# Mask storage and ordering in the Vector engine's batched edge-selection step

A Trainium2 kernel in raw Bass, reviewed for correctness before it was run.

## The reference

~~~python
import numpy as np
import jax
import jax.numpy as jnp
def _softmax(x, axis=-1):
    return jax.nn.softmax(x, axis=axis)
def _gelu(x):
    return jax.nn.gelu(x, approximate=True)
def _silu(x):
    return jax.nn.silu(x)
def _sigmoid(x):
    return jax.nn.sigmoid(x)
def _layernorm(x, axis=-1, eps=1e-05):
    m = jnp.mean(x, axis=axis, keepdims=True)
    v = jnp.var(x, axis=axis, keepdims=True)
    return (x - m) / jnp.sqrt(v + eps)
def _scatter_add(tgt, idx, src, axis=0):
    return tgt.at[idx].add(src)
def _segment_sum(src, seg, n):
    return jax.ops.segment_sum(src, seg, n)
kernel_name = 'mk_gnn_preln_d2_gnn_r8_6b447d'
def setup_inputs(seed: int=0):
    np.random.seed(seed)
    _w = jnp.asarray
    def _rec_inputs():
        import jax
        import jax.numpy as jnp
        _gk = jax.random.key(seed)
        x = -6.415e-05 + 1 * jax.random.normal(jax.random.fold_in(_gk, 1), (1250, 512), jnp.float32)
        src = jax.random.randint(jax.random.fold_in(_gk, 2), (40000,), 0, 1250, jnp.int32)
        dst = jnp.minimum((1250 * jax.random.uniform(jax.random.fold_in(_gk, 3), (40000,)) ** 2.0).astype(jnp.int32), 9999)
        _o = jnp.argsort(dst, stable=True)
        src = src[_o]
        dst = dst[_o]
        edge_type_32 = jax.random.randint(jax.random.fold_in(_gk, 13), (40000,), 0, 32, jnp.int32)
        edge_weight1 = jax.random.uniform(jax.random.fold_in(_gk, 14), (40000, 1), jnp.float32, 0.0, 0.999996)
        return (x, src, dst, edge_type_32, edge_weight1)
    x, src, dst, edge_type_32, edge_weight1 = _rec_inputs()
    def _L0_gnn_setup():
        import jax, jax.numpy as jnp
        import numpy as np
        N_NODES = 2500
        N_EDGES = 40000
        IN_FEAT = 512
        OUT_FEAT = 512
        NUM_RELS = 32
        NUM_BASES = 8
        key = jax.random.key(seed)
        ks = jax.random.split(key, 8)
        x = jax.random.normal(ks[0], (N_NODES, IN_FEAT), dtype=jnp.float32)
        bases = jax.random.normal(ks[1], (NUM_BASES, IN_FEAT, OUT_FEAT), dtype=jnp.float32) * (1.0 / np.sqrt(IN_FEAT))
        w_comp = jax.random.normal(ks[2], (NUM_RELS, NUM_BASES), dtype=jnp.float32) * (1.0 / np.sqrt(NUM_BASES))
        h_bias = jnp.zeros((OUT_FEAT,), dtype=jnp.float32)
        norm = jax.random.uniform(ks[3], (N_EDGES, 1), dtype=jnp.float32)
        src = jax.random.randint(ks[4], (N_EDGES,), 0, N_NODES, dtype=jnp.int32)
        dst = jax.random.randint(ks[5], (N_EDGES,), 0, N_NODES, dtype=jnp.int32)
        etype = jnp.sort(jax.random.randint(ks[6], (N_EDGES,), 0, NUM_RELS, dtype=jnp.int32))
        return {'x': x, 'bases': bases, 'w_comp': w_comp, 'h_bias': h_bias, 'norm': norm, 'src': src, 'dst': dst, 'etype': etype}
    _L0_gnn_all = _L0_gnn_setup()
    _L0_gnn_in = {k: v for k, v in _L0_gnn_all.items() if k in ('bases', 'w_comp', 'h_bias')}
    del _L0_gnn_all
    def _L1_gnn_setup():
        import jax, jax.numpy as jnp
        import numpy as np
        N_NODES = 6250
        N_EDGES = 50000
        IN_DIM = 512
        OUT_DIM = 512
        key = jax.random.key(seed)
        k1, k2, k3, k4 = jax.random.split(key, 4)
        x = jax.random.normal(k1, (N_NODES, IN_DIM), dtype=jnp.float32)
        edge_index = jax.random.randint(k2, (2, N_EDGES), 0, N_NODES, dtype=jnp.int64)
        W = jax.random.normal(k3, (OUT_DIM, IN_DIM), dtype=jnp.float32) / np.sqrt(IN_DIM)
        b = jax.random.normal(k4, (OUT_DIM,), dtype=jnp.float32) * 0.01
        return {'x': x, 'edge_index': edge_index, 'W': W, 'b': b}
    _L1_gnn_all = _L1_gnn_setup()
    _L1_gnn_in = {k: v for k, v in _L1_gnn_all.items() if k in ('W', 'b')}
    del _L1_gnn_all
    return {'x': x, 'src': src, 'dst': dst, 'edge_type_32': edge_type_32, 'edge_weight1': edge_weight1, 'L0_gnn_bases': _L0_gnn_in['bases'], 'L0_gnn_w_comp': _L0_gnn_in['w_comp'], 'L0_gnn_h_bias': _L0_gnn_in['h_bias'], 'L1_gnn_W': _L1_gnn_in['W'], 'L1_gnn_b': _L1_gnn_in['b']}
def reference(x, src, dst, edge_type_32, edge_weight1, L0_gnn_bases, L0_gnn_w_comp, L0_gnn_h_bias, L1_gnn_W, L1_gnn_b):
    import jax
    import jax.numpy as jnp
    def _L0_gnn_ref(x, bases, w_comp, h_bias, norm, src, dst, etype):
        import jax, jax.numpy as jnp
        import numpy as np
        N_NODES = 2500
        N_EDGES = 40000
        IN_FEAT = 512
        OUT_FEAT = 512
        NUM_RELS = 32
        NUM_BASES = 8
        n_nodes = x.shape[0]
        weight = jnp.einsum('rb,bio->rio', w_comp, bases)
        h_rel = jnp.einsum('ni,rio->rno', x, weight)
        msg = h_rel[etype, src] * norm
        out = jax.ops.segment_sum(msg, dst, num_segments=n_nodes)
        out = out + h_bias
        return out
    def _L1_gnn_ref(x, edge_index, W, b):
        import jax, jax.numpy as jnp
        import numpy as np
        N_NODES = 6250
        N_EDGES = 50000
        IN_DIM = 512
        OUT_DIM = 512
        n = x.shape[0]
        loops = jnp.arange(n, dtype=edge_index.dtype)
        row = jnp.concatenate([edge_index[0], loops])
        col = jnp.concatenate([edge_index[1], loops])
        deg = jax.ops.segment_sum(jnp.ones(row.shape[0], dtype=x.dtype), row, num_segments=n)
        dis = jax.lax.rsqrt(deg)
        norm = dis[row] * dis[col]
        h = x @ W.T + b
        out = jax.ops.segment_sum(norm[:, None] * h[row], col, num_segments=n)
        return jax.nn.relu(out)
    edge_index = jnp.stack([src, dst])
    h = jnp.maximum(_layernorm(x, axis=-1), 0.0)
    x = x + _L0_gnn_ref(h, L0_gnn_bases, L0_gnn_w_comp, L0_gnn_h_bias, edge_weight1, src, dst, edge_type_32)
    h = jnp.maximum(_layernorm(x, axis=-1), 0.0)
    x = x + _L1_gnn_ref(h, edge_index, L1_gnn_W, L1_gnn_b)
    return x
_drawn_inputs = setup_inputs
def setup_inputs(seed=0):
    import zlib
    import numpy as np
    out = dict(_drawn_inputs(seed))
    spreads = {'L0_gnn_h_bias': (0.0, 0.269)}
    factors = {'L1_gnn_b': 8.0}
    for name, (base, spread) in spreads.items():
        noise = np.random.default_rng([zlib.crc32(name.encode()), seed]).standard_normal(out[name].shape)
        drawn = base * np.exp(spread * noise) if base else spread * noise
        out[name] = jnp.asarray(drawn.astype(out[name].dtype))
    for name, factor in factors.items():
        out[name] = (out[name] * factor).astype(out[name].dtype)
    return out
~~~

## The kernel before

This version failed with a data race:

~~~text
RaceCondition: Single-core race (core 0)
WRITE(PS) without proper synchronization with prior op READ(PS) which is DVE instruction #158, but this WRITE is only synchronized with DVE instructions through #156.
Prior Instruction I-3055 : DVE TensorTensor wait:S[s_mask]>=1 out=[dt.float32@sel_set:[[1248, 128], [104, 4], [1, 64]]] in=[dt.float32@PS_set+3712:[[4096, 128], [13, 4], [0, 8], [1, 8]], dt.float32@val_set:[[2688, 128], [1, 32], [0, 8]]] op=AluOpType.mult  update:S[s_sel]++1
Current Instruction I-3057 : DVE TensorTensor wait:S[s_val]>=1 out=[dt.float32@PS_set+3712:[[4096, 128], [13, 4], [1, 8]]] in=[dt.float32@PS_set+3584:[[4096, 128], [0, 4], [1, 8]], dt.float32@dloc_set+4:[[336, 128], [1, 4], [0, 8]]] op=AluOpType.is_equal  update:S[s_mask]++1
~~~

Parts that the change does not touch are left out, as marked.

~~~python
import concourse.bass as bass
from concourse import mybir
from contextlib import ExitStack
import math
def gnn_kernel(nc, x, src, dst, etype, ew, bases, w_comp, h_bias, W1, b1, out):
    f32, bf16, f16, f8 = mybir.dt.float32, mybir.dt.bfloat16, mybir.dt.float16, mybir.dt.float8e5
    i32, u32, u16 = mybir.dt.int32, mybir.dt.uint32, mybir.dt.uint16
    ALU = mybir.AluOpType
    ACT = mybir.ActivationFunctionType
    AX = mybir.AxisListType
    P = 128
    N, D = x.shape
    E = src.shape[0]
    R, NB = w_comp.shape
    FT = D // P
    NT = -(-N // P)
    ROWS = [min(P, N - P * i) for i in range(NT)]
    EP, EC = 125, E // 125
    assert EP * EC == E
    PAD_DST = float(1 << 20)
    EPS = 1e-5
    HUP = 2.0 ** 11
    ZDOWN = 2.0 ** -29
    FAC = 4096.0
    TN = 64
    HA = NT // 2
    PORDER = [2, 9, 3, 8, 4, 0, 7, 1, 6, 5]
    TORDER = [2 * p + h for p in PORDER for h in range(2)]
    NTI = 2 * NT
# ... lines 30 to 32 left out
    SLOTS = [-(-int(E * share(i) + 2.0 * math.sqrt(E * share(i) * (1 - share(i)))) // P) for i in TORDER]
    WIN = [min(TN, 3 + math.ceil(1.2 * P * 2 * math.sqrt(N * min(TN * (i + 1), N)) / E)) for i in TORDER]
    S0 = [sum(SLOTS[:r]) for r in range(NTI)]
    SL = sum(SLOTS)
    LAST = [S0[r] + SLOTS[r] - 1 for r in range(NTI)]
    TILE_AT = [r for r in range(NTI) for _ in range(SLOTS[r])]
    C0 = -(-SL // P)
    SLP = C0 * P
    REP = 14
    WMAX = max(WIN)
    UN = 8
    ROW = 2 * D + P // 2
    BQ = 4
    BATCHES = [(s, min(BQ, S0[r] + SLOTS[r] - s), r) for r in range(NTI) for s in range(S0[r], S0[r] + SLOTS[r], BQ)]
    BATCH_AT = [n for n, (s, k, r) in enumerate(BATCHES) for _ in range(k)]
    SRING = 3
    VB = 8
    VN = SLP // VB
    NVAL = -(-SL // VB)
    VEARLY = 3
    SLV = NVAL * VB
    rec_d = nc.dram_tensor("edge_records", [E + P, 4], f32, kind="Internal").ap()
    tab0_d = nc.dram_tensor("rows_layer0", [N, ROW], f16, kind="Internal").ap()
    xbase_d = nc.dram_tensor("x_base", [N, D], f32, kind="Internal").ap()
    x1_d = nc.dram_tensor("x_layer1", [N, D], f32, kind="Internal").ap()
    cext_d = nc.dram_tensor("counts_any_order", [2, P, NT * N], f16, kind="Internal").ap()
    ctx = ExitStack()
    with ctx:
        def sb(name, shape, dt):
            return ctx.enter_context(nc.sbuf_tensor(name, shape, dt))
        def sem(name):
            return ctx.enter_context(nc.semaphore(name))
# ... lines 65 to 74 left out
        C = room_c[:, :].bitcast(f16).rearrange("p (a d) -> p a d", a=NT)
# ... lines 76 to 89 left out
        slots = sb("slots", [1, SLV], i32)
        sel = sb("sel", [P, SRING, BQ, NB * WMAX], f32)
        sel_parts = sel[:, :, :, :].rearrange("p r k c -> p (r k c)").bitcast(f16).rearrange(
            "p (r k c n) -> p r k c n", r=SRING, k=BQ, n=2)
        oh_ad = sb("oh_ad", [P, SRING, BQ, HA * WMAX], bf16)
        oh_t = sb("oh_t", [P, 2, VB // 4, P], bf16)
        val_f = sb("val_f", [P, 2, VB, NB], f32)
# ... lines 97 to 115 left out
        SQ_EW, SQ_WC, SQ_W, SQ_B, SQ_BASE, NSQ = 0, 1, 2, 3, 4, 4 + NB
# ... lines 117 to 120 left out
        SC_V, SC_W, SC_U, SC_BASE, NSC = range(5)
# ... lines 122 to 138 left out
        TZ = 6
# ... lines 140 to 176 left out
        PS = ctx.enter_context(nc.psum_tensor("PS", [P, 8, D], f32))
        CB, PB, MB, IB = 4, 5, 6, 7
        iota_n = PS[:, IB, 0:P]
        def table_of(i):
            return table_z[0:ROWS[i], i, :, :] if i < TZ else table_c[0:ROWS[i], i - TZ, :, :]
        def zbank(f):
            return PS[:, f, :].rearrange("p (b n) -> p b n", n=TN)
        NV = 16
        STEPS = [[] for _ in range(SL + NV)]
        PROD = [[] for _ in range(SL + NV)]
        NM = 3 * NB * FT
        SQ_AT, SC_AT, BS_AT, WT_AT = 2, 18, 20, 29
# ... lines 189 to 225 left out
        VEND = max(s for s, ss in enumerate(STEPS) if ss or PROD[s]) + 1
        SHARED = []
# ... lines 228 to 284 left out
        s_mask = sem("s_mask")
        s_sel = sem("s_sel")
        s_hi = sem("s_hi")
        s_lo = sem("s_lo")
# ... lines 289 to 363 left out
        UHOME = {PORDER[q]: (zt_words[0][:, D * q:D * (q + 1)] if q < 8 else
# ... lines 365 to 392 left out
        FBANK = [(0, 1, 2, 3, 4, 5, 6, 7)[j % 8] for j in range(NT)]
        BEGUN = 5
# ... lines 395 to 661 left out
        def _(dve):
# ... lines 663 to 687 left out
                v.tensor_scalar(oh_lt[:, r, :], ga, float(i), None, ALU.is_lt).then_inc(s_ohlt, 1)
            dve.wait_ge(s_enxt, 32)
            link(v.tensor_tensor(viol, e_dst, e_nxt, ALU.is_gt))
            v.reduce_sum(viol_s, viol, AX.X)
            dve.wait_ge(s_iota, 4)
            for c in range(C0):
                last = v.tensor_scalar(v3[:, c:c + 1], part_f[:, :], float(P * c), None, ALU.add)
            link(last)
            link(v.tensor_tensor(steps, v3.unsqueeze(2).to_broadcast([P, C0, NTI]),
                                 start_v.unsqueeze(1).to_broadcast([P, C0, NTI]), ALU.is_ge))
            link(v.tensor_tensor(prod, steps, d_base.unsqueeze(1).to_broadcast([P, C0, NTI]), ALU.mult))
            link(v.reduce_sum(base_p, prod, AX.X))
            link(v.tensor_tensor(prod, steps, d_win.unsqueeze(1).to_broadcast([P, C0, NTI]), ALU.mult))
            link(v.reduce_sum(win_p, prod, AX.X))
            dve.wait_ge(s_wc, 64)
            link(v.tensor_scalar(blk_i, part_i, R.bit_length() - 1, None, ALU.logical_shift_right))
            link(v.tensor_copy(blk, blk_i))
            link(v.scalar_tensor_tensor(rel[:, :], blk, -float(R), part_f[:, :], ALU.mult, ALU.add))
            link(v.tensor_scalar(wbm, iota_f[:, 0:4], blk, None, ALU.is_equal))
            link(v.tensor_tensor(wblk, wc.unsqueeze(1).to_broadcast([P, 4, NB]),
                                 wbm.unsqueeze(2).to_broadcast([P, 4, NB]), ALU.mult))
            for s in range(3):
                part = wparts[:, s, :].rearrange("p (t b) -> p t b", b=NB)
                if s < 2:
                    link(v.tensor_copy(part, wblk))
                    link(v.tensor_tensor(wblk, wblk, part, ALU.subtract))
                else:
                    v.tensor_copy(part, wblk).then_inc(s_wparts, 1)
            dve.wait_ge(s_cntmm, 1)
            link(v.reduce_sum(cnt_v, PS[:, 0, 0:NTI * 20].rearrange("p (r c) -> p r c", c=20), AX.X))
            link(v.scalar_tensor_tensor(a_v, start_v, -float(P), cnt_v, ALU.mult, ALU.add))
            v.tensor_copy(d_v[:, 0:1], a_v[:, 0:1])
            link(v.tensor_tensor(d_v[:, 1:NTI], a_v[:, 1:NTI], a_v[:, 0:NTI - 1], ALU.subtract))
            link(v.tensor_tensor(prod, steps, d_v.unsqueeze(1).to_broadcast([P, C0, NTI]), ALU.mult))
            link(v.reduce_sum(off_f, prod, AX.X))
            link(v.scalar_tensor_tensor(off_f, v3, float(P), off_f, ALU.mult, ALU.add))
            link(v.tensor_scalar(off_f, off_f, float(E), 0.0, ALU.min, ALU.max))
            v.tensor_copy(offs, off_f).then_inc(s_offs, 1)
            def moments0(i):
                r = ROWS[i]
                dve.wait_ge(s_xin[i], 16)
                link(v.bn_stats(stats[0:r, :], x_in[0:r, i, :]))
                link(v.bn_aggr(mv[0:r, i, :], stats[0:r, :]))
            for i in range(NT):
                moments0(i)
            v.memset(stats[:, :], 0.0).then_inc(s_stat0, 1)
            dve.wait_ge(s_padr, 16 * C0)
            v.tensor_copy(low_f, padr[:, :, 0, 1])
            link(v.tensor_tensor(w_f, padr[:, :, 0, 1], base_p, ALU.subtract))
            link(v.tensor_scalar(bw_f, win_p, -1.0, float(TN), ALU.mult, ALU.add))
            link(v.tensor_tensor(w_f, w_f, bw_f, ALU.min))
            link(v.tensor_scalar(w_f, w_f, 0.0, None, ALU.max))
            link(v.tensor_tensor(bw_f, base_p, w_f, ALU.add))
            for c in range(C0):
                v.tensor_scalar(padr[:, c, :, 1], padr[:, c, :, 1], bw_f[:, c:c + 1], None, ALU.subtract).then_inc(s_loc, 1)
            for c in range(C0):
                v.tensor_copy(typ16[:, c, :], padr[:, c, :, 2]).then_inc(s_loc, 1)
            dve.wait_ge(s_sd0, 1)
            link(v.reciprocal(rstd[:, :], rstd[:, :]))
            v.scalar_tensor_tensor(nmr[:, :], mv[:, :, 0], -1.0, rstd[:, :], ALU.mult, ALU.mult).then_inc(s_nmr0, 1)
            def low(i):
                dve.wait_ge(s_h0hi, i + 1)
                t = table_of(i)
                v.tensor_tensor(t[:, 1, :], x_in[0:ROWS[i], i, :], t[:, 0, :], ALU.subtract).then_inc(s_h0lo, 1)
            dve.wait_ge(s_slotmm, 1)
            v.tensor_copy(slots[0:1, :], PS[0:1, CB, 0:SLV]).then_inc(s_slots, 1)
            v.tensor_copy(row_f, PS[0:1, PB, 0:SLP])
            dve.wait_ge(s_tr, 3)
            v.tensor_copy(dloc[:, :], PS[:, 1, 0:SLV])
            v.tensor_copy(srcs[:, :], PS[:, 2, 0:SLV])
            link(v.tensor_copy(wtT[:, :], PS[:, 3, 0:SLV]))
            link(v.tensor_tensor(valid, dloc[:, :], win_c, ALU.is_lt))
            link(v.reduce_sum(have, valid[:, 0:SL], AX.X))
            link(v.tensor_scalar(have, have, -float(E) / P, None, ALU.add))
            v.tensor_tensor(same[:, 0:SL - REP], row_f[:, REP:SL], row_f[:, 0:SL - REP], ALU.is_equal)
            link(v.tensor_scalar(tile_s, srcs[:, :], P.bit_length() - 1, None, ALU.logical_shift_right))
            v.reduce_sum(same[:, SL:SL + 1], same[:, 0:SL - REP], AX.X).then_inc(s_have, 1)
            low(0)
            link(v.tensor_copy(tile_f, tile_s))
            link(v.tensor_scalar(code[:, :], tile_f, HA - 0.5, -float(HA), ALU.is_gt, ALU.mult))
            low(1)
            link(v.tensor_tensor(tile_f, tile_f, code[:, :], ALU.add))
            link(v.tensor_tensor(tile_f, tile_f, win_c, ALU.mult))
            low(2)
            link(v.tensor_tensor(code[:, :], tile_f, dloc[:, :], ALU.add))
            dve.wait_ge(s_okmm, 1)
            link(v.tensor_scalar(ok3, PS[:, 0, 0:3], 0.0, None, ALU.is_equal))
            link(v.tensor_reduce(ok, ok3, AX.X, ALU.min))
            v.tensor_scalar(flag[0:1, :], ok[0:1, :], -1.0, 1.0, ALU.mult, ALU.add).then_inc(s_flag, 1)
            link(v.tensor_scalar(valid, valid, ok, None, ALU.mult))
            v.scalar_tensor_tensor(dloc[:, :], dloc[:, :], 1.0, valid, ALU.add, ALU.mult)
            v.scalar_tensor_tensor(code[:, :], code[:, :], 1.0, valid, ALU.add, ALU.mult).then_inc(s_cols, 1)
            low(3)
            def largest(n):
                dve.wait_ge(s_sqt[n], 1)
                bank = PB if n == 0 else MB
                link(v.tensor_reduce(sq_max[0:NSQ, :], PS[0:NSQ, bank, 0:P], AX.X, ALU.max))
                v.tensor_scalar(sq_diag[0:NSQ, :], ident[0:NSQ, 0:NSQ], sq_max[0:NSQ, :], None, ALU.mult).then_inc(s_sqd[n], 1)
                dve.wait_ge(s_sqall[n], 1)
                link(v.tensor_copy(sq_all[:, :], PS[:, bank, 0:NSQ]))
            def powers(lo, hi):
                bd, he, sc, us = (t[:, lo:hi] for t in (bound, half_e, scale_i, unscale_i))
                link(v.tensor_scalar(bd, bd, 1e-36, 1e36, ALU.max, ALU.min))
                link(v.tensor_scalar(he, bd.bitcast(i32), 23, None, ALU.logical_shift_right))
                link(v.tensor_scalar(he, he, 3.0, None, ALU.add))
                link(v.tensor_scalar(he, he, 1, None, ALU.logical_shift_right))
                v.tensor_scalar(sc, he, -1.0, 127.0 + 79.0, ALU.mult, ALU.add)
                link(v.tensor_scalar(us, he, 127.0 - 79.0, None, ALU.add))
                v.tensor_scalar(sc, sc, 23, None, ALU.logical_shift_left)
                link(v.tensor_scalar(us, us, 23, None, ALU.logical_shift_left))
            HH = 1.001 * D
            largest(0)
            link(v.tensor_scalar(bound[:, SC_V:SC_V + 1], sq_all[:, SQ_EW:SQ_EW + 1], sq_all[:, SQ_WC:SQ_WC + 1], None, ALU.mult))
            powers(SC_V, SC_V + 1)
            link(v.tensor_scalar(wtT[:, :], wtT[:, :], scale[:, SC_V:SC_V + 1], None, ALU.mult))
            for i in range(4, NT):
                low(i)
            def one_hot_types(k):
                dve.wait_ge(s_types, k + 1)
                if k >= 2:
                    dve.wait_ge(s_look, k - 1)
                v.tensor_scalar(oh_t[:, k % 2, :, :].rearrange("p j e -> p (j e)"), PS[:, MB, 0:VB // 4 * P], rel[:, :], None,
                                ALU.is_equal).then_inc(s_oht, 1)
            def values(k):
                dve.wait_ge(s_look, k + 1)
                v.tensor_tensor(val_f[:, k % 2, :, :], PS[:, MB, 0:VB * NB].rearrange("p (t b) -> p t b", b=NB),
                                wtT[:, VB * k:VB * (k + 1)].unsqueeze(2).to_broadcast([P, VB, NB]),
                                ALU.mult).then_inc(s_valf, 1)
                hi, lo = (val_parts[:, VB * k:VB * (k + 1), :, s] for s in (1, 0))
                dve.wait_ge(s_valhi, k + 1)
                v.tensor_tensor(lo, val_f[:, k % 2, :, :], hi, ALU.subtract).then_inc(s_val, 1)
            for k in range(VEARLY):
                one_hot_types(k)
                values(k)
            dve.wait_ge(s_flag, 1)
            any_order = dve.value_load(flag[0:1, 0:1], min_val=0, max_val=1)
            with dve.If(any_order > 0):
                for h in range(2):
                    v.tensor_scalar(any_own[:, h:h + 1], part_f[:, :], 1.0 - TN * h, None, ALU.add)
                dve.wait_ge(s_tab0, 16 * 2 * NT)
                dve.wait_ge(s_val, VEARLY)
                v.memset(any_c, 0)
                v.memset(any_x[:, :, :], 0.0).then_inc(s_any_m, 1)
                dve.wait_ge(s_any_m, 1)
                with dve.Fori(0, EC) as j:
                    def column(t):
                        return t[:, bass.ds(j, 1)]
                    v.tensor_copy(any_src, column(e_src)).then_inc(s_any_v, 1)
                    v.tensor_copy(any_typ, column(e_typ)).then_inc(s_any_v, 1)
                    v.tensor_copy(any_srcf, column(e_src)).then_inc(s_any_v, 1)
                    v.tensor_copy(any_dstf, column(e_dst)).then_inc(s_any_v, 1)
                    v.tensor_scalar(any_w, column(e_wt), 1.0 / HUP, None, ALU.mult).then_inc(s_any_v, 1)
                    dve.wait_ge(s_any_g, (j + 1) * 32)
                    dve.wait_ge(s_any_v, j * 8 + 5)
                    v.tensor_scalar(any_val, any_wc, any_w, None, ALU.mult).then_inc(s_any_v, 1)
                    v.tensor_tensor(any_h, gath[0:EP, 0, 0:D], gath[0:EP, 0, D:2 * D], ALU.add).then_inc(s_any_v, 1)
                    for i in range(NT):
                        v.tensor_scalar(any_s[:, i, :], iota_f[0:EP, :], float(P * i), any_srcf, ALU.add, ALU.is_equal)
                        last = v.tensor_scalar(any_d[:, i, :], iota_f[0:EP, :], float(P * i), any_dstf, ALU.add, ALU.is_equal)
                    last.then_inc(s_any_v, 1)
                    dve.wait_ge(s_any_v, j * 8 + 8)
                    for h in range(2):
                        if h:
                            dve.wait_ge(s_any_z, j * 2 + 1)
                        v.scalar_tensor_tensor(
                            any_sel, iota_n[0:EP, 0:TN].unsqueeze(1).to_broadcast([EP, NB, TN]), any_own[0:EP, h:h + 1],
                            any_val.unsqueeze(2).to_broadcast([EP, NB, TN]), ALU.is_equal, ALU.mult).then_inc(s_any_sel, 1)
                    for i in range(NT):
                        r = ROWS[i]
                        dve.wait_ge(s_any_x, j * NT + (i + 1))
                        v.tensor_tensor(any_x[0:r, i, :], PS[0:r, MB, :], any_x[0:r, i, :], ALU.add).then_inc(s_any_xa, 1)
                    for i in range(NT):
                        dve.wait_ge(s_any_c, j * NT + (i + 1))
                        v.tensor_tensor(any_c[:, i, :], PS[:, 0:3, :].rearrange("p k n -> p (k n)")[:, 0:N], any_c[:, i, :],
                                        ALU.add).then_inc(s_any_ca, 1)
                    dve.wait_ge(s_any_xa, j * NT + NT)
                    dve.wait_ge(s_any_ca, j * NT + NT)
                v.reduce_sum(any_deg, any_c, AX.X).then_inc(s_any_xi, 1)
                dve.wait_ge(s_any_xi, 1)
                v.tensor_copy(deg[:, :], any_deg)
                for i in range(NT):
                    r = ROWS[i]
                    dve.wait_ge(s_any_out, 16 * (2 * i + 1))
                    v.tensor_tensor(any_x[0:r, i, :], x_row[0:r, :], any_x[0:r, i, :], ALU.add).then_inc(s_any_fin, 1)
                for i in range(NT):
                    if i:
                        dve.wait_ge(s_any_out, 16 * (2 * NT + 2 * i))
                    v.tensor_copy(any_stage, any_c[:, i, :]).then_inc(s_any_fin, 1)
                    dve.wait_ge(s_any_out, 16 * (2 * NT + 2 * i + 1))
                    dve.wait_ge(s_any_fin, NT + 2 * i + 1)
                    v.tensor_tensor(any_stage, any_c[:, i, :], any_stage, ALU.subtract).then_inc(s_any_fin, 1)
                dve.wait_ge(s_any_out, 16 * 4 * NT)
            v.memset(sq_max[:, :], 0.0).then_inc(s_go, 1)
            def select(n):
                s, k, r = BATCHES[n]
                w = WIN[r]
                there = n % SRING
                if n >= SRING:
                    before = BATCHES[n - SRING]
                    dve.wait_ge(s_used, before[0] + before[1])
                mask = PS[:, IB, P:P + BQ * WMAX].rearrange("p (k d) -> p k d", k=BQ)[:, 0:k, 0:w]
                v.tensor_tensor(mask, iota_n[:, 0:w].unsqueeze(1).to_broadcast([P, k, w]),
                                dloc[:, s:s + k].unsqueeze(2).to_broadcast([P, k, w]), ALU.is_equal).then_inc(s_mask, 1)
                v.tensor_tensor(oh_ad[:, there, 0:k, 0:HA * w],
                                iota_n[:, 0:HA * w].unsqueeze(1).to_broadcast([P, k, HA * w]),
                                code[:, s:s + k].unsqueeze(2).to_broadcast([P, k, HA * w]), ALU.is_equal)
                dve.wait_ge(s_mask, n + 1)
                v.tensor_tensor(sel[:, there, 0:k, 0:NB * w].rearrange("p k (b d) -> p k b d", b=NB),
                                mask.unsqueeze(2).to_broadcast([P, k, NB, w]),
                                val[:, s:s + k, :].unsqueeze(3).to_broadcast([P, k, NB, w]), ALU.mult).then_inc(s_sel, 1)
            def flush(r):
                i, q, h = TORDER[r], r // 2, r % 2
                for f in range(FT):
                    hi, lo = (zt[q % 2][:, s, f, :, TN * h:TN * (h + 1)] for s in range(2))
                    dve.wait_ge(s_hi, FT * r + f + 1)
                    v.scalar_tensor_tensor(lo, zbank(f), ZDOWN, hi, ALU.mult, ALU.subtract).then_inc(s_lo, 1)
                if r:
                    dve.wait_ge(s_cst, 2 * r)
                v.tensor_copy(c_i[:, 0, :], PS[:, CB, 0:HA * TN]).then_inc(s_ci, 1)
                dve.wait_ge(s_ci, r + 1)
                v.tensor_scalar(c_i[:, 1, :], c_i[:, 0, :], int(FAC).bit_length() - 1, None, ALU.logical_shift_right)
                v.tensor_scalar(c_i[:, 0, :], c_i[:, 0, :], int(FAC) - 1, None, ALU.bitwise_and).then_inc(s_cand, 1)
            def own(r):
                i = TORDER[r]
                n = min(TN, N - TN * i)
                dve.wait_ge(s_cst, 2 * r + 2)
                mine = C[:, i // 2, TN * i:TN * i + n]
                at = TN * (i % 2)
                v.tensor_tensor(mine, mine, ident[:, at:at + n], ALU.add).then_inc(s_own, 1)
                dve.wait_ge(s_own, r + 1)
                if r:
                    dve.wait_ge(s_deg, r)
                v.reduce_sum(deg_p[:, :], C[:, :, TN * i:TN * i + n], AX.X).then_inc(s_degp, 1)
                dve.wait_ge(s_degp, r + 1)
                v.tensor_tensor(deg[:, :], deg[:, :], deg_p[:, :], ALU.add).then_inc(s_deg, 1)
            def scales():
                dve.wait_ge(s_sqb, NB + 1)
                largest(1)
                link(v.tensor_reduce(bound[:, SC_BASE:SC_BASE + 1], sq_all[:, SQ_BASE:SQ_BASE + NB], AX.X, ALU.max))
                v.tensor_copy(bound[:, SC_W:SC_W + 1], sq_all[:, SQ_W:SQ_W + 1]).then_inc(s_sqread, 1)
                link(v.scalar_tensor_tensor(bound[:, SC_U:SC_U + 1], sq_all[:, SQ_W:SQ_W + 1], HH, sq_all[:, SQ_B:SQ_B + 1],
                                            ALU.mult, ALU.add))
                link(v.tensor_scalar(bound[:, SC_U:SC_U + 1], bound[:, SC_U:SC_U + 1], 2.0, None, ALU.mult))
                powers(SC_W, NSC)
                v.tensor_scalar(unscale_x[:, :], unscale[:, SC_V:SC_V + 1], unscale[:, SC_BASE:SC_BASE + 1],
                                1.0 / (HUP * ZDOWN), ALU.mult, ALU.mult).then_inc(s_scaled[1], 1)
                dve.wait_ge(s_scaled[1], 1)
            def split_base(n):
                dve.wait_ge(s_bhi, n + 1)
                v.scalar_tensor_tensor(base_hl[:, n, 1, :, :], base_in[:, n + 2, :, :], scale[:, SC_BASE:SC_BASE + 1],
                                       base_hl[:, n, 0, :, :], ALU.mult, ALU.subtract).then_inc(s_blo, 1)
            def split_w(f):
                dve.wait_ge(s_whi, f + 1)
                v.scalar_tensor_tensor(w1t[:, 1, f, :], PS[:, MB, :], scale[:, SC_W:SC_W + 1], w1t[:, 0, f, :],
                                       ALU.mult, ALU.subtract).then_inc(s_wlo, 1)
            def layer1(q):
                r = ROWS[PORDER[q]]
                x1 = x1_t[0:r, q % 2, :]
                dve.wait_ge(s_xb[q % 2], 16 * (q // 2 + 1))
                if q == 0:
                    dve.wait_ge(s_bias, 32)
                v.tensor_tensor(x1, x1, hb_t[0:r, :], ALU.add).then_inc(s_hb, 1)
                dve.wait_ge(s_hb, q + 1)
                dve.wait_ge(s_prod, q + 1)
                v.scalar_tensor_tensor(x1, PS[0:r, PB, :], unscale_x[0:r, :], x1, ALU.mult, ALU.add).then_inc(s_x1, 1)
                dve.wait_ge(s_x1, q + 1)
                v.bn_stats(stats[0:r, :], x1).then_inc(s_bn, 1)
                dve.wait_ge(s_bn, q + 1)
                v.bn_aggr(mv[0:r, q, :], stats[0:r, :]).then_inc(s_stat1, 1)
                dve.wait_ge(s_sd1, q + 1)
                v.reciprocal(rstd[0:r, q:q + 1], rstd[0:r, q:q + 1]).then_inc(s_rcp1, 1)
                dve.wait_ge(s_rcp1, q + 1)
                v.scalar_tensor_tensor(nmr[0:r, q:q + 1], mv[0:r, q, 0:1], -1.0, rstd[0:r, q:q + 1],
                                       ALU.mult, ALU.mult).then_inc(s_nmr1, 1)
            def turned(q):
                r = ROWS[PORDER[q]]
                hi, lo = (hT_t[:, s, :, 0:r] for s in range(2))
                dve.wait_ge(s_hhi, q + 1)
                v.tensor_tensor(lo, PS[:, MB, :].rearrange("p (f n) -> p f n", f=FT)[:, :, 0:r], hi,
                                ALU.subtract).then_inc(s_hlo, 1)
            def add_b(q):
                i = PORDER[q]
                r = ROWS[i]
                dve.wait_ge(s_u, q + 1)
                v.scalar_tensor_tensor(u_t[0:r, i, :], PS[0:r, MB, :], unscale[0:r, SC_W:SC_W + 1], b1_t[0:r, :],
                                       ALU.mult, ALU.add).then_inc(s_ub, 1)
            def degrees():
                dve.wait_ge(s_deg, NTI)
                v.memset(stats[:, :], 0.0).then_inc(s_degsum, 1)
                dve.wait_ge(s_sqrt, 1)
                link(v.reciprocal(deg[:, :], deg_p[:, :]))
                v.tensor_scalar(dis_up[:, :], deg[:, :], scale[:, SC_U:SC_U + 1], None, ALU.mult)
                v.tensor_scalar(deg_p[:, :], deg[:, :], unscale[:, SC_U:SC_U + 1], None, ALU.mult).then_inc(s_dis, 1)
                dve.wait_ge(s_dis, 1)
            def scaled_u(q):
                i = PORDER[q]
                r = ROWS[i]
                dve.wait_ge(s_uhi, q + 1)
                v.scalar_tensor_tensor(u_part(i, 1)[0:r, :], u_t[0:r, i, :], dis_up[0:r, i:i + 1], u_part(i, 0)[0:r, :],
                                       ALU.mult, ALU.subtract).then_inc(s_uev, 1)
            dve.wait_ge(s_val, VEARLY)
            sent = 0
            for s in range(VEND):
                while (sent < len(BATCHES) and BATCHES[sent][0] <= s + 8
                       and (sent < SRING or sum(BATCHES[sent - SRING][0:2]) - 1 <= s)):
                    dve.wait_ge(s_val, min(NVAL, (BATCHES[sent][0] + BATCHES[sent][1] - 1) // VB + 1))
                    select(sent)
                    sent += 1
                for kind, k in STEPS[s]:
                    if kind == "flush":
                        flush(k)
                    elif kind == "own":
                        own(k)
                    elif kind == "types":
                        one_hot_types(k)
                    elif kind == "look":
                        values(k)
                    elif kind == "scale":
                        scales()
                    elif kind == "bsplit":
                        split_base(k)
                    elif kind == "wt":
                        split_w(k)
                    elif kind == "x1":
                        layer1(k)
                    elif kind == "turn":
                        turned(k)
                    elif kind == "proj":
                        add_b(k)
                    elif kind == "deg":
                        degrees()
                    elif kind == "usplit":
                        scaled_u(k)
            turned(NT - 1)
            add_b(NT - 1)
            scaled_u(NT - 1)
            for j in range(NT):
                r = ROWS[j]
                dve.wait_ge(s_relu, j + 1)
                if j != PORDER[-1]:
                    dve.wait_ge(s_back[j], 16)
                x1 = final(j)[0:r, :]
                v.tensor_tensor(x1, out_tmp(j)[0:r, :], x1, ALU.add).then_inc(s_res, 1)
        @block.tensor
        def _(pe):
            mm, tr = nc.tensor.matmul, nc.tensor.transpose
            pe.wait_ge(s_ohlt, NTI)
            pe.wait_ge(s_ident, 1)
            for j in range(EC // 20):
                last = mm(PS[:, 0, 0:NTI * 20], ones_b[0:EP, :], oh_lt[:, :, 20 * j:20 * (j + 1)], start=(j == 0),
                          stop=(j == EC // 20 - 1))
            last.then_inc(s_cntmm, 1)
            pe.wait_ge(s_loc, 2 * C0)
            for c in range(C0):
                mm(PS[0:1, CB, P * c:P * (c + 1)], w_f[:, c:c + 1], ident[:, :], start=True, stop=True)
                last = mm(PS[0:1, PB, P * c:P * (c + 1)], low_f[:, c:c + 1], ident[:, :], start=True, stop=True)
            last.then_inc(s_slotmm, 1)
            for bank, field in ((1, 1), (2, 0), (3, 3)):
                for c in range(C0):
                    last = tr(PS[:, bank, P * c:P * (c + 1)], padr[:, c, :, field], ident[:, :])
                last.then_inc(s_tr, 1)
            pe.wait_ge(s_have, 1)
            mm(PS[:, 0, 0:1], ones[:, :], have, start=True, stop=True)
            mm(PS[:, 0, 1:2], ones[0:EP, :], viol_s, start=True, stop=True)
            mm(PS[:, 0, 2:3], ones[0:1, :], same[:, SL:SL + 1], start=True, stop=True).then_inc(s_okmm, 1)
            def largest(n):
                bank = PB if n == 0 else MB
                tr(PS[0:NSQ, bank, 0:P], sq[:, :], ident[:, :]).then_inc(s_sqt[n], 1)
                pe.wait_ge(s_sqd[n], 1)
                mm(PS[:, bank, 0:NSQ], ones[0:NSQ, :], sq_diag[0:NSQ, :], start=True, stop=True).then_inc(s_sqall[n], 1)
            pe.wait_ge(s_sq0, 3)
            largest(0)
            def types(k):
                shared_free(pe, ("types", k))
                for j in range(VB // 4):
                    for t in range(4):
                        s = VB * k + 4 * j + t
                        last = mm(PS[R * t:R * (t + 1), MB, P * j:P * (j + 1)], ident_b[:, s % P:s % P + 1].to_broadcast([P, R]),
                                  typ16[:, s // P, :], start=True, stop=True)
                last.then_inc(s_types, 1)
            def look(k):
                shared_free(pe, ("look", k))
                for j in range(VB // 4):
                    for s in range(3):
                        last = mm(PS[:, MB, 4 * NB * j:4 * NB * (j + 1)], oh_t[:, k % 2, j, :], wparts[:, s, :],
                                  start=(s == 0), stop=(s == 2))
                last.then_inc(s_look, 1)
            pe.wait_ge(s_wparts, 1)
            for k in range(VEARLY):
                types(k)
                look(k)
            pe.wait_ge(s_flag, 1)
            any_order = pe.value_load(flag[0:1, 0:1], min_val=0, max_val=1)
            with pe.If(any_order > 0):
                for n in range(NB):
                    pe.wait_ge(s_bin[n], 16)
                with pe.Fori(0, EC) as j:
                    for h in range(2):
                        pe.wait_ge(s_any_sel, j * 2 + (h + 1))
                        pe.nop(nofuse=True)
                        if h:
# ... lines 1089 to 1126 left out
            def edges(s, at):
# ... lines 1128 to 1131 left out
                if k == 0:
                    pe.wait_ge(s_sel, n + 1)
                if s == S0[r]:
                    pe.wait_ge(s_zero, (FT + 1) * (r + 1))
# ... lines 1136 to 1206 left out
            def gcn(j, qs):
# ... lines 1208 to 1214 left out
                if j == 7:
                    pe.wait_ge(s_sel, len(BATCHES))
                def one(q, t, lhs):
                    i = PORDER[q]
# ... lines 1219 to 1249 left out
_INS = ['x', 'src', 'dst', 'edge_type_32', 'edge_weight1', 'L0_gnn_bases', 'L0_gnn_w_comp', 'L0_gnn_h_bias',
        'L1_gnn_W', 'L1_gnn_b']
def kernel(**inputs):
# ... lines 1253 to 1258 left out
    for name in _INS:
        a = _np.ascontiguousarray(inputs[name])
        arrays[f"in_{name}_dram"] = a
        args.append(nc.dram_tensor(f"in_{name}_dram", a.shape, _mybir.dt.from_np(a.dtype), kind="ExternalInput").ap())
    shape = inputs["x"].shape
    args.append(nc.dram_tensor("out_0_dram", shape, _mybir.dt.float32, kind="ExternalOutput").ap())
# ... lines 1265 to 1268 left out
~~~

## The change

The selection step builds a 0/1 window mask in the iota PSUM bank, then multiplies it by the packed edge values to give `sel`. The change gives the mask two places in that bank, chosen by the parity of the batch. A wait on `s_sel` makes batch n start its mask only after batch n-2 has finished reading the same place. Consecutive batches can then follow each other without waiting for the latest multiply.

~~~diff
--- before.py
+++ after.py
@@ -884,9 +884,11 @@
                 there = n % SRING
                 if n >= SRING:
                     before = BATCHES[n - SRING]
                     dve.wait_ge(s_used, before[0] + before[1])
-                mask = PS[:, IB, P:P + BQ * WMAX].rearrange("p (k d) -> p k d", k=BQ)[:, 0:k, 0:w]
+                mask = PS[:, IB, P:P + 2 * BQ * WMAX].rearrange("p (m k d) -> p m k d", m=2, k=BQ)[:, n % 2, 0:k, 0:w]
+                if n >= 2:
+                    dve.wait_ge(s_sel, n - 1)
                 v.tensor_tensor(mask, iota_n[:, 0:w].unsqueeze(1).to_broadcast([P, k, w]),
                                 dloc[:, s:s + k].unsqueeze(2).to_broadcast([P, k, w]), ALU.is_equal).then_inc(s_mask, 1)
                 v.tensor_tensor(oh_ad[:, there, 0:k, 0:HA * w],
                                 iota_n[:, 0:HA * w].unsqueeze(1).to_broadcast([P, k, HA * w]),
~~~

## The check

The check is the build for the chip, then a run in the instruction-level simulator with its race detector on. The run must end, and the outputs must be finite and agree with the reference within bounds. The ways it can end:

A. it passes
B. a data race: two accesses to the same memory (SBUF, PSUM or DRAM) that nothing orders, a PSUM bank conflict among them
C. a semaphore race: a wait that different increments can meet, or an increment or clear that is not ordered with a wait and can change what the wait sees
D. deadlock or hang: instructions wait on each other for ever, whether the build finds the cycle, the simulator stops, or the run times out
E. NaN or inf turns up in an output or on the way
F. wrong values: finite, but they differ from the reference by more than the check allows
G. a read of memory that was never written or still holds another tile's data, or an access out of bounds
H. the build refuses the kernel: no space, an operand or instruction that the hardware rules do not allow, or a check of the builder such as low-precision accumulation
I. the chip stops the program with an error

## The review, before the run

**Mask reuse (the reported race).** The mask is written by the first `tensor_tensor` of `select(n)` and read by the last one, both on DVE. The report shows that program order on DVE does not count as ordering. The old place was rewritten at n=1 with only instruction #156 observed.

Batch n now uses half `n % 2`, so its previous user is batch n-2. `s_sel` rises once per select, so `dve.wait_ge(s_sel, n - 1)` means selects 0..n-2 are complete.
- n=1: the other half, never used before, so no wait is needed.
- n=2: waits for 1, so `sel(0)` has read half 0.
- n=3: waits for 2, so `sel(1)` has read half 1.

This covers both write-after-read and write-after-write. Read-after-write keeps `dve.wait_ge(s_mask, n + 1)`.

**Place and size.** From the report, the `sel` row of 1248 is 3·4·8·WMAX, so WMAX is 13. The view takes 2·4·13 = 104 columns from column 128 and ends at 232 of 512. Half 0 is elements 3712..3763 of `PS` and half 1 is 3764..3815. `iota_n` ends at 3711, so nothing overlaps.

Tracking cannot be per bank for DVE against itself. In the old run, `oh_ad` (#157) read iota in bank 7 right after mask write #156 with no wait, and it was not reported.

**Bank IB against other engines.** In the code shown, bank 7 holds only iota and masks during the edge loop, and only DVE uses it there. PE takes it over in `gcn` at `j == 7`, after `pe.wait_ge(s_sel, len(BATCHES))`. That still covers every mask write and iota read, since each select ends in its `s_sel` increment.

**Operands.** Integer index `n % 2` drops a dimension, so the mask is still `[P, k, w]` and only the offset changes. Each of the three instructions has one PSUM tensor input, within the limit in the Trainium skill, "PSUM — Partial Sum Buffer". The mask is written as fp32, which that page allows.

**Deadlock.** The new wait names increments of DVE instructions already issued, so it cannot block for ever. The `s_used` wait is unchanged. It is issued only when the last slot of batch n-3 is at or before the current step.

**`oh_ad` and `sel` rings.** There are three places. PE waits for `s_sel` n+1 at a batch's first slot, and DVE waits for `s_used` at the end of batch n-3. This also orders DVE's own rewrite through PE.

**`val`.** `s_val` covers the low half directly. It covers the high half through DVE's own `s_valhi` wait.

**Uninitialised reads.** The mask is read over exactly the `[k, w]` written in the same select.

**Numerics.** The mask is 1 or 0. The product passes the packed fp16 pair through or gives signed zero, as before.

**Least trusted place.** The earlier run stopped at the second select, so nothing later has been exercised with this selection code. In `flush`, `v.tensor_scalar(c_i[:, 1, :], c_i[:, 0, :], ...)` reads `c_i[:, 0]`. The next instruction rewrites `c_i[:, 0]` in place, and the only wait before the two is `s_ci`.

By the strict rule in the report this is also an unobserved write-after-read. It differs from the reported case in that the second instruction reads and writes the same elements with the same pattern the first one reads. The rest of the loop is careful, as with `dve.wait_ge(s_deg, r)` before `deg_p` is rewritten. Nothing shown settles whether the detector objects to the in-place pair, so this is the main remaining risk.

A smaller risk is the hidden schedule. Values for k ≥ 3 must be issued by DVE before a select waits for them. The change does not touch this.

**Other DVE reuse in the loop.** `stats` is ordered through `s_stat1` and `s_sd1`. `deg_p` is ordered through `s_deg`. `x1` is ordered through `s_hb` and `s_x1`.

Chances: A 0.66, B 0.20, C 0.02, D 0.05, E 0.01, F 0.03, G 0.01, H 0.01, I 0.01.

Forecast: A.

## The result

The version produced NaN or inf.

~~~text
NonfiniteError: deg has 30 nonfinite elements, 2.34375%
~~~

## The repair

A later version passed the same check. Against the failing version:

~~~diff
--- before.py
+++ after.py
@@ -969,19 +969,19 @@
                                 ALU.subtract).then_inc(s_hlo, 1)
             def add_b(q):
                 i = PORDER[q]
                 r = ROWS[i]
                 dve.wait_ge(s_u, q + 1)
                 v.scalar_tensor_tensor(u_t[0:r, i, :], PS[0:r, MB, :], unscale[0:r, SC_W:SC_W + 1], b1_t[0:r, :],
                                        ALU.mult, ALU.add).then_inc(s_ub, 1)
             def degrees():
                 dve.wait_ge(s_deg, NTI)
-                v.memset(stats[:, :], 0.0).then_inc(s_degsum, 1)
+                v.tensor_scalar(deg[:, :], deg[:, :], 1.0, None, ALU.max).then_inc(s_degsum, 1)
                 dve.wait_ge(s_sqrt, 1)
                 link(v.reciprocal(deg[:, :], deg_p[:, :]))
                 v.tensor_scalar(dis_up[:, :], deg[:, :], scale[:, SC_U:SC_U + 1], None, ALU.mult)
                 v.tensor_scalar(deg_p[:, :], deg[:, :], unscale[:, SC_U:SC_U + 1], None, ALU.mult).then_inc(s_dis, 1)
                 dve.wait_ge(s_dis, 1)
             def scaled_u(q):
                 i = PORDER[q]
                 r = ROWS[i]
                 dve.wait_ge(s_uhi, q + 1)
~~~

## Why

The fault is in `degrees()`, which the change does not touch. `link(v.reciprocal(deg[:, :], deg_p[:, :]))` runs over all 128 partitions and all node tiles, but the last tile is not full.

**The count.** `N` is 1250, so `NT` is 10 and the last tile has 1250 − 9·128 = 98 rows. Partitions 98..127 of that tile hold no node: 30 entries. One entry per partition and tile makes 128·10 = 1280, and 30/1280 = 2.34375%, which is exactly the figure in the message.

**Why those entries are zero.** `own(r)` adds each node's self-loop with `v.tensor_tensor(mine, mine, ident[:, at:at + n], ALU.add)`. For half-tile i = 19, `n = min(TN, N - TN * i)` is min(64, 1250 − 1216) = 34 and `at` is 64. The identity columns 64..97 are therefore added, which gives a one to partitions 64..97. Half-tile i = 18 serves partitions 0..63. Partitions 98..127 get no self-loop. No edge has a source there either, because every `src` is below 1250. `deg` there stays 0, whereas every real node has at least 1.

**The order of events.** `degrees()` waits for `s_deg` to reach `NTI`, so all 20 sums are in `deg`. The memset of `stats` touches no degree and carries the increment of `s_degsum`. After `s_sqrt`, DVE takes the reciprocal of `deg_p` into `deg`. The code between those two semaphores is left out; the names and the use indicate that it writes the square root of `deg` into `deg_p`. The square root of 0 is 0, which is finite, so `deg_p` raises nothing. Its reciprocal is inf, and the tensor named is `deg`. Had the counts themselves been NaN, `deg_p` would have held them first, because `reduce_sum` in `own` writes it before `deg`.

**The link to the change.** The earlier version stopped at the mask of the batch that starts at slot 4 (`dloc_set+4`), long before the degrees. The new mask places and the wait on `s_sel` let the run go on to lines not reached before. They did not create the zeros.

**The repair.** One line replaces the memset: `v.tensor_scalar(deg[:, :], deg[:, :], 1.0, None, ALU.max).then_inc(s_degsum, 1)`. It raises the 30 zeros to 1 before `s_degsum` lets the square root start, so the reciprocal there is 1. For real nodes it changes nothing, because their degree already includes the self-loop. It removes the division by zero itself; the 30 values remain mere padding. The repair also drops the `stats` memset. That clear was not needed: the later version passes without it.

**Not settled.** The declaration and first clearing of `deg`, the square root, and the count matmuls are left out. The message does not name the 30 positions; the exact count and the repair point to them.

## On a chip

No harm on a chip is shown: `scaled_u` reads only `dis_up[0:r, i:i + 1]`, so it never uses the 30 padding entries, while any other readers of `dis_up` and the readers of the `deg_p` values derived from `deg` are left out. This rests on the code alone; no skill page states what the Vector engine's reciprocal gives for zero.

## The review in hindsight

The review was right about the mask: the run got past all the selects and flushes to `degrees()` with no race. That run and the later pass also close its doubt about `c_i`, whose lines did not change.

It missed the fault after its own warning: "so nothing later has been exercised with this selection code". It followed that only into ordering. "`deg_p` is ordered through `s_deg`" checked who may write when, not which values arrive, and "**Numerics.** The mask is 1 or 0" stopped at the changed tensor and its product. E got 0.01, though the review checked no values in the rest of the loop.

The printed code was enough to raise the suspicion, though the square root and the first clearing of `deg` are left out. `ROWS` gives 98 for the last tile, `own` limits the self-loop to `n`, and `degrees()` takes the reciprocal over `deg_p[:, :]`. `layer1` slices its reciprocal as `rstd[0:r, q:q + 1]`, and that contrast points to the place, though the full-width `v.reciprocal(rstd[:, :], rstd[:, :])` of layer 0 raised nothing.

## What to carry to other kernels

When a version was stopped early by a checker, a repair of that stop exposes the code behind it, so check the values there as well as the ordering. For each reciprocal, work out what the partitions beyond the last tile's real rows hold: here 1250 nodes in tiles of 128 left 30 zeros. Either slice to the real rows, and then check what later readers take from the rest, or give the padding a finite, harmless value before the operation, because the check also refuses nonfinite values on the way.
